# A change to a kernel

A Trainium2 kernel in raw Bass. Each change is traced through the code before it is run; then its result is given, and at the end why.

## The inputs

From the reference program:

~~~python
kernel_name = 'mk_gnn_resnorm_d2_gnn_r16_a52e92'
~~~

The reference program's inputs, by name, type and shape:

~~~text
x: float32 [3125, 256]
src: int32 [103125]
dst: int32 [103125]
edge_weight: float32 [103125]
L0_gnn_W1: float32 [256, 256]
L0_gnn_b1: float32 [256]
L0_gnn_W2: float32 [256, 256]
L0_gnn_b2: float32 [256]
L1_gnn_Wl1: float32 [256, 256]
L1_gnn_Wr1: float32 [256, 256]
L1_gnn_att1: float32 [4, 64]
L1_gnn_b1: float32 [256]
L1_gnn_Wl2: float32 [256, 256]
L1_gnn_Wr2: float32 [256, 256]
L1_gnn_att2: float32 [1, 256]
L1_gnn_b2: float32 [256]
~~~

## The kernel

This version passes the check below. Parts that the changes do not touch are left out, as marked.

~~~python
from contextlib import ExitStack
import numpy as np
import concourse.bass as bass
from concourse import mybir
from concourse.alu_op_type import AluOpType as ALU
ACT = mybir.ActivationFunctionType
AX = mybir.AxisListType
F32 = mybir.dt.float32
F32R = mybir.dt.float32r
BF16 = mybir.dt.bfloat16
I32 = mybir.dt.int32
TN = 125
CH = 256
GR = 5
GPT = TN // GR
BLK = 32
ROW = 256
KP = 17
# ... lines 19 to 32 stand in the diff
    def raised(self, by):
        self.value += by
        return (self, self.value)
class Queues:
    def __init__(self, sem):
        self.lists = {n: [] for n in ("sync", "tensor", "vector", "scalar", "gpsimd")}
        self.done = {n: Counter(sem(f"{n}_done")) for n in ("tensor", "vector", "scalar", "gpsimd")}
    def put(self, engine, fn, after=(), counter=None, by=1):
        token = counter.raised(by) if counter else None
        self.lists[engine].append((fn, [a for a in after if a], counter, by))
        return token
    def pe(self, fn, after=(), last=False):
        return self.put("tensor", fn, after, self.done["tensor"] if last else None)
    def dve(self, fn, after=()):
        return self.put("vector", fn, after, self.done["vector"])
    def act(self, fn, after=()):
        return self.put("scalar", fn, after, self.done["scalar"])
    def pool(self, fn, after=()):
        return self.put("gpsimd", fn, after, self.done["gpsimd"])
    def dma(self, counter, out, in_, after=(), engine="sync"):
        return self.put(engine, lambda e: e.dma_start(out, in_), after, counter, 16)
    def emit(self, engine, e):
        seen = {}
        for fn, after, counter, by in self.lists[engine]:
            for c, value in after:
                if seen.get(c, 0) < value:
                    e.wait_ge(c.handle, value)
                    seen[c] = value
# ... lines 61 to 67 left out
def reach(E, N):
    degree = max(E / N, 1.0)
# ... lines 70 to 73 left out
        for half in range(2):
# ... lines 75 to 88 left out
    NJ = NT // 5
    p = np.arange(128, dtype=np.float32)[:, None]
    R = 5 * KP
# ... lines 92 to 108 left out
    sh, order = np.zeros((128, R), np.float32), np.zeros((128, R), np.float32)
# ... lines 110 to 116 left out
    s2, hm = np.zeros((128, 2 * KP), np.float32), np.zeros((128, 4), np.float32)
# ... lines 118 to 133 left out
    return np.ascontiguousarray(np.concatenate(list(parts.values()), axis=1).astype(np.float32)), where
def gnn_program(nc, A, NT, E, where):
    NJ = NT // 5
    N = NT * TN
    R = 5 * KP
    NROW = NT * KP
    NB = A["first"].shape[1]
    CW = A["dsort"].shape[1] - 1
    NP = NT * KP
    SC = NT * TN
# ... lines 144 to 147 left out
    Q = Queues(sem)
    cnt = lambda name: Counter(sem(name))
# ... lines 150 to 157 left out
    PS = [ctx.enter_context(nc.psum_tensor(f"bank{i}", [128, 512], F32)) for i in range(8)]
    CON = sb("con", [128, A["const"].shape[1]])
    K = lambda name, p=128: CON[0:p, where[name][0]:where[name][1]]
    IOTA = K("iota")[:, 0:TN + 1]
    IDN = K("ident")
# ... lines 163 to 174 left out
    LAST = sb("last", [128, NJ, 2, R])
# ... lines 176 to 181 left out
    t_con = Q.dma(d_con, CON[:], A["const"])
    def loaded(counter, out, in_, after=(), engine="sync"):
        return Q.dma(counter, out, in_, after, engine)
    gcn = ExitStack()
    sg = lambda name, shape, dt=F32: gcn.enter_context(nc.sbuf_tensor(name, shape, dt))
    HP = [sg(f"hp{i}", [TN, NT, CH]) for i in range(2)]
    RING = sg("ring", [128, NRING, SC])
    FLD = sg("fld", [128, NJ, 2, 3, TN])
    early = HP[1][:].rearrange("p t c -> p (t c)")
    GSD = early[:, 0:2 * ROW * NJ].bitcast(I32).rearrange("p (j c) -> p j c", j=NJ)
    GEW = early[:, 2 * ROW * NJ:3 * ROW * NJ].rearrange("p (j c) -> p j c", j=NJ)
    TSD = early[0:R, 3 * ROW * NJ:5 * ROW * NJ].bitcast(I32).rearrange("p (j c) -> p j c", j=NJ)
    XST = [sg(f"xst{i}", [TN, CH]) for i in range(3)]
    OHW = 12
    OHS = sg("ohs", [128, OHW, 2, TN + 1])
    W1S = sg("w1s", [128, 2, CH])
    CNT = sg("cnt", [TN, NJ])
    CNB = sg("cnb", [TN, NJ])
    STF = sg("stf", [TN, NJ])
    STI = sg("sti", [TN, NJ], I32)
    IXF = sg("ixf", [R, NJ])
    IXI = sg("ixi", [R, NJ], I32)
    GF = [sg(f"gf{i}", [TN, ROW]) for i in range(6)]
    KS = [[sg(f"ks{i}_{j}", [TN, ROW]) for i in range(3)] for j in range(2)]
    DEG = sg("deg", [TN, NJ, GR])
    VAL = sg("val", [TN, NJ])
    DGR = sg("dgr", [NT, TN])
    DG = [sg(f"dg{i}", [TN, NT]) for i in range(3)]
    HT = [sg(f"ht{i}", [128, 2, TN]) for i in range(2)]
    ZB = [sg(f"zb{i}", [TN, CH]) for i in range(4)]
    XL = [sg(f"xl{i}", [TN, CH + 4]) for i in range(2)]
    SMALL = [sg(f"small{i}", [TN, 16]) for i in range(2)]
    XRS = [sg(f"xrs{i}", [TN, 2 * CH]) for i in range(2)]
    PF = [XRS[i // 2][0:R, (i % 2) * CH:(i % 2 + 1) * CH] for i in range(4)] + [sg(f"pf{i}", [R, ROW]) for i in range(4, 7)]
    PB = sg("pb", [R, ROW], BF16)
    PM = sg("pm", [R, 772], BF16)
    LF = sg("lf", [R, NJ, ROW])
    FL = [sg(f"fl{i}", [R, NJ]) for i in range(5)]
    CS = sg("cs", [R, NJ, 2])
    CSB = sg("csb", [4, NROW, 2])
    VALT = sg("valt", [R, 2 * NJ])
    CSP = sg("csp", [R, NJ, 2])
    STAT = sg("stat", [128, 4])
    SUMS = sg("sums", [1, 8])
    DSI = RING[:, 1, SC - CW - 1:SC].bitcast(I32)
# ... lines 227 to 300 stand in the diff
    t_w2 = loaded(d_w2, W2S[:], A["W2"].rearrange("(k p) n -> p k n", p=128))
    for l in range(2):
        loaded(d_wl, WL[l][:, :, 0:CH], A[f"Wl{l + 1}"].rearrange("(k p) n -> p k n", p=128))
        t_wl = loaded(d_wl, WR[l][:, :, 0:CH], A[f"Wr{l + 1}"].rearrange("(k p) n -> p k n", p=128))
        loaded(d_at, ATB[l][:], A[f"att{l + 1}"].broadcast_to([128, CH]))
        t_at = loaded(d_at, ATC[l][:], A[f"att{l + 1}c"])
    t_fld = [None] * NJ
    t_deg = [None] * NJ
    t_ksfree = [None, None]
# ... lines 310 to 328 stand in the diff
        for r in range(GR):
            t_deg[j] = Q.dve(lambda e, r=r: e.scalar_tensor_tensor(GF[2][:] if r % 2 else GF[3][:], drel[:], float(r), eww[:], op0=ALU.is_equal, op1=ALU.mult, accum_out=DEG[:, j, r:r + 1]), [t6, t_deg[j]])
        t_fields.append(t_deg[j])
# ... lines 332 to 339 stand in the diff
    t_fldfree = [None]
    ROWS_AT = [LG + 2 * jj for jj in range(NJ)]
    build_banks = (0, 1, 2)
    t_bank = [None] * 3
    t_oh = [None] * OHW
    ring_free = [[] for _ in range(NRING)]
    t_at_tile = [None] * NT
    quart = [(q * 4, min(4, GPT - q * 4)) for q in range((GPT + 3) // 4)]
    slot_no = [0]
    bank_no = [0]
    d_ad = [cnt(f"d_ad{i}") for i in range(NRING)]
    def build_quartet(t, q):
        g0, ng = quart[q]
        bk = bank_no[0] % 3
        bank_no[0] += 1
        bank = PS[build_banks[bk]]
        for gi in range(ng):
            g = t * GPT + g0 + gi
            j, p = g // TN, g % TN
            for half in range(2):
                o = slot_no[0] % OHW
                slot_no[0] += 1
                put = Q.pool if half and (t not in ROWS_AT or q < 3) else Q.dve
                t1 = put(lambda e, j=j, p=p, half=half, o=o: e.tensor_scalar(OHS[:, o, 0, :], IOTA, FLD[:, j, half, 0, p:p + 1], None, op0=ALU.is_equal), [t_fld[j], t_oh[o], t_uns])
                t2 = Q.dve(lambda e, j=j, p=p, half=half, o=o: e.tensor_scalar(OHS[:, o, 1, :], IOTA, FLD[:, j, half, 1, p:p + 1], FLD[:, j, half, 2, p:p + 1], op0=ALU.is_equal, op1=ALU.mult), [t_fld[j], t_oh[o], t_uns])
                tm = Q.pe(lambda e, gi=gi, half=half, o=o, bank=bank: e.matmul(bank[0:TN, gi * TN:(gi + 1) * TN], OHS[:, o, 0, 0:TN], OHS[:, o, 1, 0:TN], start=(half == 0), stop=(half == 1)), [t1, t2, t_bank[bk]], last=True)
                t_oh[o] = tm
# ... lines 367 to 373 stand in the diff
    def apply_part(t, s0, s1, layer, acc, first_after):
        bank = PS[3 + acc]
        tm = None
        for s in range(s0, s1):
            tm = Q.pe(lambda e, s=s: e.matmul(bank[0:TN, 0:CH], RING[0:TN, t % NRING, s * TN:(s + 1) * TN], HP[layer][:, s, :], start=(s == 0), stop=(s == NT - 1)), [t_hp[layer][s]] + first_after, last=(s == NT - 1))
        return tm
    t_z = [None] * 4
    t_ht = [None, None]
    t_pt = [None]
    t_pm = [None]
    def post1_vec(t, tm, acc):
        z, h = ZB[0], ZB[1]
        t1 = Q.dve(lambda e: e.tensor_tensor(z[:], PS[3 + acc][0:TN, 0:CH], HP[0][:, t, :], op=ALU.add), [tm, t_z[0]])
        t_acc[acc] = t1
        t2 = Q.dve(lambda e: e.scalar_tensor_tensor(z[:], z[:], DIS[:, t:t + 1], BB[0][:], op0=ALU.mult, op1=ALU.add), [t1, t_b])
        t3 = Q.dve(lambda e: e.scalar_tensor_tensor(h[:], z[:], 0.01, z[:], op0=ALU.mult, op1=ALU.max), [t2, t_z[1]])
        t_z[0] = t3
        return t3
    def transposes(src, t_src, k):
        for c in range(2):
            tp = Q.pe(lambda e, c=c: e.matmul(PS[5][:, c * TN:(c + 1) * TN], src[:, c * 128:(c + 1) * 128], IDN[0:TN, 0:TN], start=True, stop=True, is_transpose=True), [t_src, t_pt[0]], last=(c == 1))
        te = Q.act(lambda e: e.activation(HT[k][:], PS[5][:, 0:2 * TN].rearrange("p (k n) -> p k n", k=2), ACT.Copy), [tp, t_ht[k]])
        t_pt[0] = te
        return tp, te
    def post1_mm(t, te, k):
        for c in range(2):
            tm = Q.pe(lambda e, c=c: e.matmul(PS[6][0:TN, 0:CH], HT[k][:, c, :], W2S[:, c, :], start=(c == 0), stop=(c == 1)), [te, t_w2, t_pm[0]], last=(c == 1))
        t_ht[k] = tm
        tv = Q.act(lambda e: e.activation(HP[1][:, t, :], PS[6][0:TN, 0:CH], ACT.Copy, scale=DIS[:, t:t + 1]), [tm] + early_read)
        t_pm[0] = tv
        t_hp[1][t] = tv
    def dis_chain():
        d_deg = cnt("d_deg")
        tw = Q.dma(d_deg, DEGD.rearrange("(j p r) -> p j r", j=NJ, p=TN), DEG[:], list(t_deg))
        tr = Q.dma(d_deg, DGR[:], DEGD.rearrange("(t n) -> t n", t=NT), [tw])
        tp = Q.pe(lambda e: e.matmul(PS[7][0:TN, 0:NT], DGR[:], IDN[0:NT, 0:NT], start=True, stop=True, is_transpose=True), [tr, t_fldfree[0]], last=True)
        t1 = Q.dve(lambda e: e.tensor_scalar(DG[0][:], PS[7][0:TN, 0:NT], 1.0, None, op0=ALU.add), [tp])
        t_fldfree[0] = t1
        t2 = Q.dve(lambda e: e.tensor_scalar(DG[1][:], DG[0][:], 0.0, None, op0=ALU.is_gt), [t1])
        t3 = Q.dve(lambda e: e.tensor_tensor(DG[2][:], DG[0][:], DG[1][:], op=ALU.mult), [t2])
        t4 = Q.dve(lambda e: e.scalar_tensor_tensor(DG[0][:], DG[1][:], -1.0, DG[2][:], op0=ALU.mult, op1=ALU.add), [t3])
        t5 = Q.dve(lambda e: e.tensor_scalar(DG[2][:], DG[0][:], 1.0, None, op0=ALU.add), [t4])
        t6 = Q.act(lambda e: e.activation(DG[0][:], DG[2][:], ACT.Sqrt), [t5])
        t7 = Q.dve(lambda e: e.reciprocal(DG[2][:], DG[0][:]), [t6])
        t8 = Q.dve(lambda e: e.tensor_tensor(DIS[:], DG[2][:], DG[1][:], op=ALU.mult), [t7])
        for t in range(NT):
            t_hp[0][t] = Q.act(lambda e, t=t: e.activation(HP[0][:, t, :], HP[0][:, t, :], ACT.Copy, scale=DIS[:, t:t + 1]), [t8, t_raw[t]])
# ... lines 421 to 424 left out
    def rows_of_tiles(jj):
        src, dst = TSD[:, jj, 0:ROW], TSD[:, jj, ROW:2 * ROW]
        df, sf, dl, eq, p1, p2, ge = (x[:, :] for x in PF)
        a = t_pfree[0] + [t_pad]
        t1 = Q.pool(lambda e: e.tensor_copy(df, dst), [t_tsd[jj]] + a)
        t2 = Q.pool(lambda e: e.tensor_copy(sf, src), a)
        t3 = Q.pool(lambda e: e.tensor_scalar(dl, df, K("v125", R)[:, jj:jj + 1], None, op0=ALU.subtract), [t1, t_con])
        t4 = Q.pool(lambda e: e.tensor_tensor(ge[:, 0:ROW - 1], df[:, 1:ROW], df[:, 0:ROW - 1], op=ALU.subtract))
        t5 = Q.pool(lambda e: e.tensor_scalar(p1, df, df[:, 0:1], BIG, op0=ALU.is_equal, op1=ALU.mult))
        t6 = Q.pool(lambda e: e.tensor_scalar(p2, df, df[:, ROW - 1:ROW], BIG, op0=ALU.is_equal, op1=ALU.mult))
        t7 = Q.pool(lambda e: e.tensor_scalar(PB[:], dl, K("win", R), None, op0=ALU.subtract), [t3])
        t8 = Q.pool(lambda e: e.tensor_scalar(eq[:, 0:ROW - 1], ge[:, 0:ROW - 1], 0.0, BIG, op0=ALU.is_equal, op1=ALU.mult), [t4])
# ... lines 437 to 442 left out
        for half in range(2):
# ... lines 444 to 447 left out
        for half in range(2):
# ... lines 449 to 451 left out
        for half in range(2):
# ... lines 453 to 457 left out
        t_fldfree[0] = te2
# ... lines 459 to 461 left out
    def chains_of_rows():
        tp = Q.pe(lambda e: e.matmul(PS[7][0:R, 0:NJ], K("sh85", R), FL[0][:], start=True, stop=True), [t_row[-1], t_fldfree[0]], last=True)
        t1 = Q.dve(lambda e: e.tensor_scalar(FL[2][:], PS[7][0:R, 0:NJ], K("k16", R), None, op0=ALU.add), [tp])
        t2 = Q.dve(lambda e: e.tensor_tensor(FL[3][:], FL[0][:], FL[1][:], op=ALU.is_equal))
        t3 = Q.dve(lambda e: e.tensor_tensor(FL[4][:], FL[2][:], FL[1][:], op=ALU.is_equal), [t1])
        t4 = Q.dve(lambda e: e.tensor_scalar(CS[:, :, 0], FL[3][:], 1.0, BIG, op0=ALU.subtract, op1=ALU.mult), [t2])
        t5 = Q.dve(lambda e: e.tensor_scalar(CS[:, :, 1], FL[4][:], 1.0, BIG, op0=ALU.subtract, op1=ALU.mult), [t3])
        t6 = Q.dve(lambda e: e.tensor_scalar(LF[:, :, ROW - 1], FL[4][:], -1.0, 1.0, op0=ALU.mult, op1=ALU.add), [t3])
        d_cs = cnt("d_cs")
        tq = Q.pe(lambda e: e.matmul(PS[7][0:R, 0:2 * NJ], K("order", R), CS[:].rearrange("p j c -> p (j c)"), start=True, stop=True), [t4, t5, t1], last=True)
        t5b = Q.dve(lambda e: e.tensor_copy(CSP[:].rearrange("p j c -> p (j c)"), PS[7][0:R, 0:2 * NJ]), [tq])
        tw = Q.dma(d_cs, CSD.rearrange("j p c -> p j c"), CSP[:], [t5b])
        tr = Q.dma(d_cs, CSB[:].rearrange("p n c -> p (n c)"), CSD.rearrange("(o j) p c -> o (j p c)", o=1).broadcast_to([4, 2 * NROW]), [tw])
        t_fldfree[0] = t5b
        for jj in range(NJ):
            for half in range(2):
                tq = Q.pe(lambda e, jj=jj, half=half: e.matmul(PS[7][:, half * R:(half + 1) * R], LF[:, jj, half * 128:(half + 1) * 128], IDN[0:R, 0:R], start=True, stop=True, is_transpose=True), [t6, t_fldfree[0]], last=(half == 1))
            t_fldfree[0] = Q.dve(lambda e, jj=jj: e.tensor_copy(LAST[:, jj, :, :], PS[7][:, 0:2 * R].rearrange("p (h n) -> p h n", h=2)), [tq])
        t7 = Q.dve(lambda e: e.memset(CRF[:, 0:1], -BIG))
        t8 = Q.dve(lambda e: e.tensor_copy(CRF[:, 1:1 + NROW], CSB[:, :, 1]), [tr])
        t9 = Q.dve(lambda e: e.tensor_tensor(ARV[:], CSB[:, :, 0], CSB[:, :, 1], op=ALU.add), [tr])
        t10 = Q.dve(lambda e: e.tensor_tensor(AFW[:], CSB[:, :, 0], CRF[:, 0:NROW], op=ALU.add), [t7, t8])
        return t10
    def verdict():
        t1 = Q.dve(lambda e: e.tensor_reduce(STAT[0:TN, 0:1], VAL[:], axis=AX.X, op=ALU.add), [t_fields[-1], t_stat])
        t2 = Q.dve(lambda e: e.tensor_reduce(STAT[0:R, 1:2], VALT[:], axis=AX.X, op=ALU.add), t_pfree[1])
        tp = Q.pe(lambda e: e.matmul(PS[7][0:1, 0:3], K("ones"), STAT[:, 0:3], start=True, stop=True), [t1, t2, t_uns, t_fldfree[0]], last=True)
        t3 = Q.dve(lambda e: e.tensor_scalar(SUMS[:, 0:2], PS[7][0:1, 0:2], float(E), None, op0=ALU.not_equal), [tp])
        t4 = Q.dve(lambda e: e.tensor_scalar(SUMS[:, 2:3], PS[7][0:1, 2:3], 0.0, None, op0=ALU.not_equal))
        t5 = Q.dve(lambda e: e.tensor_reduce(SUMS[:, 4:5], SUMS[:, 0:3], axis=AX.X, op=ALU.max), [t3, t4])
        t_fldfree[0] = t4
        return Q.dve(lambda e: e.tensor_copy(FLAG[:, 0:1], SUMS[:, 4:5]), [t5])
    def attention_weights():
        prev = []
        for l in range(2):
            H = HS[l]
            t0 = Q.dve(lambda e, l=l: e.memset(AZ[l][:], 0.0))
            for half in range(2):
                if H == 1:
                    t = Q.dve(lambda e, l=l, half=half: e.tensor_scalar(AZ[l][:, half, 4:5], ATC[l][:, half:half + 1], 0.4, None, op0=ALU.mult), [t0, t_at])
                else:
                    t = Q.dve(lambda e, l=l, half=half: e.tensor_scalar(AZ[l][:, half, 4 + 10 * half:4 + 10 * half + 6:5], K("mb"), ATC[l][:, half:half + 1], 0.4, op0=ALU.mult, op1=ALU.mult), [t0, t_at, t_con])
            for W in (WL[l], WR[l]):
                at = ATB[l][:].unsqueeze(1).broadcast_to([128, 2, CH])
                t1 = Q.dve(lambda e, W=W, at=at: e.tensor_tensor(ATW[0][:], W[:, :, 0:CH], at, op=ALU.mult), [t_wl, t_at] + prev)
                t2 = Q.dve(lambda e, H=H: e.tensor_reduce(ATR[:, :, 0:H], ATW[0][:].rearrange("p k (h c) -> p k h c", h=H), axis=AX.X, op=ALU.add), [t1] + prev)
                t3 = Q.dve(lambda e, W=W, H=H: e.tensor_scalar(W[:, :, CH:CH + H], ATR[:, :, 0:H], 0.6, None, op0=ALU.mult), [t2])
                prev = [t3]
            t4 = Q.dve(lambda e, l=l: e.tensor_scalar(ATB[l][:], ATB[l][:], 0.4, None, op0=ALU.mult), prev)
            prev = [t4, t]
        return prev
# ... lines 513 to 525 stand in the diff
    parts = [round(i * NT / len(quart)) for i in range(len(quart) + 1)]
    for it in range(NT + LG + 2):
        ta = it - LG
# ... lines 529 to 534 stand in the diff
                t_z[1], t_te = transposes(ZB[1], t_h, ta % 2)
            if q == 5 and ta - 1 in last1:
                post1_mm(ta - 1, t_te, ta % 2)
            if 0 <= ta < NT:
                tm = apply_part(ta, parts[q], parts[q + 1], 0, ta % 2, [t_at_tile[ta], t_acc[ta % 2]])
        if it < NT:
            r = it % NRING
            stored[r] = Q.dma(d_ad[r], AD[it], RING[0:TN, r, :], [t_at_tile[it]])
# ... lines 543 to 555 stand in the diff
            columns_of_tiles(ROWS_AT.index(it - 1), *rows)
        if it == ROWS_AT[-1] + 2:
            early_read.append(t_row[-1])
            t_chain = chains_of_rows()
            t_flag = verdict()
    order = list(range(NT - NRING, NT)) + list(range(NT - NRING))
    slot = {t: t % NRING for t in order[:NRING]}
    for i in range(NRING, NT):
        slot[order[i]] = slot[order[i - NRING]]
    t_in = {t: t_at_tile[t] for t in order[:NRING]}
# ... lines 566 to 572 stand in the diff
    t_xro = [{}, {}]
    t_xl, t_xrs = [None, None], [None, None]
    def norm(y, t_y, yc, out, sm, t_sum, free, sq):
        t1 = Q.dve(lambda e: e.tensor_scalar(sm[:, 1:2], sm[:, 0:1], -1.0 / CH, None, op0=ALU.mult), [t_sum])
        t2 = Q.dve(lambda e: e.tensor_scalar(yc, y, sm[:, 1:2], None, op0=ALU.add), [t1, t_y])
        t3 = Q.act(lambda e: e.activation(sq, yc, ACT.Square, accum_out=sm[:, 2:3]), [t2])
        t4 = Q.dve(lambda e: e.tensor_scalar(sm[:, 3:4], sm[:, 2:3], 1.0 / CH, EPS, op0=ALU.mult, op1=ALU.add), [t3])
        t5 = Q.act(lambda e: e.activation(sm[:, 4:5], sm[:, 3:4], ACT.Sqrt), [t4])
        t6 = Q.dve(lambda e: e.reciprocal(sm[:, 5:6], sm[:, 4:5]), [t5])
        return Q.dve(lambda e: e.tensor_scalar(out, yc, sm[:, 5:6], None, op0=ALU.mult), [t6] + free)
    def post2_vec(i, t, tm):
        acc, b = i % 2, i % 3
        sm = SMALL[i % 2]
        z, y, yc, x1 = (ZB[k][:] for k in range(4))
        tl = t_xs[i]
        t1 = Q.dve(lambda e: e.tensor_tensor(z, PS[3 + acc][0:TN, 0:CH], HP[1][:, t, :], op=ALU.add), [tm, t_z[0]])
        t_acc[acc] = t1
        t2 = Q.dve(lambda e: e.scalar_tensor_tensor(y, z, DIS[:, t:t + 1], BB[1][:], op0=ALU.mult, op1=ALU.add), [t1, t_z[1]])
        t3 = Q.dve(lambda e: e.scalar_tensor_tensor(z, y, 1.0, XST[b][:], op0=ALU.mult, op1=ALU.add, accum_out=sm[:, 0:1]), [t2, tl, t_sm[i % 2]])
        t_xsfree[b] = t3
        t4 = norm(z, t3, yc, x1, sm, t3, [t_z[3], t_x1read[0]], y)
# ... lines 594 to 597 left out
    def tables(l, t, k, t_ht_ready, HTk, M1, M2, XLk, XRk, free1, free2, w, cols):
        H = HS[l]
        for c in range(2):
            tm1 = Q.pe(lambda e, c=c: e.matmul(M1[0:TN, 0:CH + H], HTk[:, c, :], WL[l][:, c, :], start=(c == 0), stop=(c == 1)), [t_ht_ready] + t_attw + free1, last=(c == 1))
        ta = Q.act(lambda e: e.activation(XLk[:, 0:CH + H], M1[0:TN, 0:CH + H], ACT.Copy), [tm1, t_xl[k]] + t_lsf[k])
        td = Q.dma(d_tab[l][k], TAB[l][t * TN:(t + 1) * TN, :], XLk[:, 0:CH + H], [ta])
        t_xl[k] = td
        t_tab[l].append(td)
        yield ta
        for c in range(2):
            tm2 = Q.pe(lambda e, c=c: e.matmul(M2[0:TN, 0:CH + H], HTk[:, c, :], WR[l][:, c, :], start=(c == 0), stop=(c == 1)), free2, last=(c == 1))
        t_ht[k] = tm2
        th = Q.act(lambda e: e.activation(XRk[:, 0:CH].bitcast(F32R), M2[0:TN, 0:CH], ACT.Copy), [tm2, t_xrs[k]])
        th2 = Q.act(lambda e: e.activation(ARN[l][:, t, :], M2[0:TN, CH:CH + H], ACT.Copy))
        yield th2
        tl = Q.dve(lambda e: e.tensor_tensor(XRk[:, CH:2 * CH].bitcast(F32R), M2[0:TN, 0:CH], XRk[:, 0:CH], op=ALU.subtract), [th2])
# ... lines 614 to 616 left out
        t1 = Q.dve(lambda e: e.tensor_tensor(w[0], M2[0:TN, 0:CH], XLk[:, 0:CH], op=ALU.add), [ta] + cols)
        t2 = Q.dve(lambda e: e.tensor_tensor(LSF[l][:, t, :], M2[0:TN, CH:CH + H], XLk[:, CH:CH + H], op=ALU.add))
        yield t2
        ta2 = Q.act(lambda e: e.activation(w[1], w[0], ACT.Abs), [t1] + cols)
        t3 = Q.dve(lambda e: e.tensor_tensor(w[0], w[1], ATB[l][0:TN, :], op=ALU.mult), [ta2])
        t4 = Q.dve(lambda e: e.tensor_reduce(w[2][:, 0:H], w[0].rearrange("p (h c) -> p h c", h=H), axis=AX.X, op=ALU.add), [t3] + cols)
        t5 = Q.dve(lambda e: e.tensor_tensor(LSF[l][:, t, :], LSF[l][:, t, :], w[2][:, 0:H], op=ALU.add), [t4, t2])
# ... lines 624 to 631 left out
    prev = None
# ... lines 633 to 738 left out
    def attention(l, tab_ready, xr_ready):
# ... lines 740 to 804 left out
        def logits(c):
# ... lines 806 to 817 left out
            if n == NCH - 1:
                tl = linear(t, t * KP + KP - 1)
                for a in range(2):
                    tm = Q.pe(lambda e, a=a: e.matmul(bank[:, a * 128:(a + 1) * 128], ALB[:, a, :], IDN, start=False, stop=(a == 1), is_transpose=True, skip_group_check=True), [tl], last=(a == 1))
                t_alb[0] = tm
            return tm
        def softmax_rows(t, tl, it):
# ... lines 825 to 827 left out
            bank = PS[LBK[b]]
# ... lines 829 to 832 left out
            def s1():
                t1 = Q.dve(lambda e: e.tensor_tensor_scan(F1[:], F[:, 0:ROW], Lrow, -BIG, op0=ALU.add, op1=ALU.max), [tl, t_m3[t], st1[0]])
                t2 = Q.dve(lambda e: e.tensor_tensor_scan(F2[:, ::-1], F[:, ROW:0:-1], F1[:, ::-1], -BIG, op0=ALU.add, op1=ALU.max), [t1, st1[0]])
                st["g"] = t2
                st["sg"] = Q.dve(lambda e: e.tensor_tensor(SGM[:].rearrange("p (x k) -> p x k", x=2), S2.rearrange("p (x k) -> p x k", x=2), F2[:, 0:ROW:ROW - 1].unsqueeze(2).broadcast_to([128, 2, KP]), op=ALU.mult), [t2, st1[0]])
            def s2():
                chp = bank[0:H, ROW:ROW + 2 * KP]
                tp = Q.pe(lambda e: e.matmul(chp, K("hm")[:, 0:H], SGM[:], start=True, stop=True), [st["sg"]], last=True)
                row = slice(t * KP, (t + 1) * KP)
                t1 = Q.dve(lambda e: e.tensor_tensor_scan(VW[0:H, KP:2 * KP], AFW[0:H, row], chp[:, KP:2 * KP], -BIG, op0=ALU.add, op1=ALU.max), [tp, t_chain])
                t2 = Q.dve(lambda e: e.tensor_tensor_scan(VW[0:H, 0:KP][:, ::-1], ARV[0:H, row][:, ::-1], chp[:, 0:KP][:, ::-1], -BIG, op0=ALU.add, op1=ALU.max))
                t3 = Q.dve(lambda e: e.tensor_tensor(CC[0:H, 1, 1:KP], VW[0:H, KP:2 * KP - 1], CRF[0:H, t * KP + 1:(t + 1) * KP], op=ALU.add), [t1, t_cc0, st2[0]])
                st["cc"] = Q.dve(lambda e: e.tensor_tensor(CC[0:H, 0, 0:KP - 1], VW[0:H, 1:KP], CRF[0:H, t * KP + 1:(t + 1) * KP], op=ALU.add), [t2])
            def s3():
                exp_ = bank[:, ROW + 64:ROW + 64 + 2 * KP]
                tp = Q.pe(lambda e: e.matmul(exp_, K("hmt", 4)[0:H, :], CC[0:H, :, :].rearrange("p x k -> p (x k)"), start=True, stop=True), [st["cc"]], last=True)
                st2[0] = tp
                t1 = Q.dve(lambda e: e.tensor_tensor(SGM[:], exp_, S2, op=ALU.mult), [tp])
                t2 = Q.dve(lambda e: e.tensor_reduce(CRL[:], SGM[:].rearrange("p (x k) -> p x k", x=2), axis=AX.X, op=ALU.add), [t1])
                t3 = Q.dve(lambda e: e.scalar_tensor_tensor(F1[:], Pm, CRL[:, 1:2], F2[:], op0=ALU.add, op1=ALU.max), [t2])
                t4 = Q.dve(lambda e: e.scalar_tensor_tensor(F3[:], Sm, CRL[:, 0:1], F1[:], op0=ALU.add, op1=ALU.max), [t3, st3[0]])
                t_m3free[b] = t4
                t5 = Q.dve(lambda e: e.tensor_tensor(F2[:], Lrow, F3[:], op=ALU.subtract), [t4])
                st["e"] = Q.act(lambda e: e.activation(EX[:], F2[:], ACT.Exp), [t5, st3[0]])
                st1[0] = st["e"]
            def s4():
                for x, src in ((0, EX), (1, F3)):
                    for a in range(2):
                        tp = Q.pe(lambda e, x=x, a=a, src=src: e.matmul(bank[:, (2 * x + a) * 128:(2 * x + a + 1) * 128], src[:, a * 128:(a + 1) * 128], IDN, start=True, stop=True, is_transpose=True), [st["e"]], last=(x == 1 and a == 1))
                st3[0] = tp
                for a in range(2):
                    v = bank[:, a * 128:(a + 1) * 128].rearrange("p (g x) -> p g x", g=4)[:, :, 0:20].rearrange("p g (h k) -> p g h k", k=5)[:, :, 0:H, 0:4]
                    out = GV[:, r0:r0 + 16, a, CH:CH + H].rearrange("p (k g) h -> p g h k", g=4)
                    t1 = Q.dve(lambda e, out=out, v=v: e.tensor_copy(out, v), [tp])
                v = bank[:, 0:256].rearrange("p (a n) -> p a n", a=2)[:, :, 4:4 + 5 * H:5]
                t_ex[t] = Q.dve(lambda e: e.tensor_copy(GV[:, r0 + 16, :, CH:CH + H], v), [tp])
            def s5():
                for a in range(2):
                    v = bank[:, 256 + a * 128:256 + (a + 1) * 128].rearrange("p (g x) -> p g x", g=4)[:, :, 0:20].rearrange("p g (h k) -> p g h k", k=5)[:, :, 0:H, 0:4]
                    out = GV[:, r0:r0 + 16, a, CH + H:CH + 2 * H].rearrange("p (k g) h -> p g h k", g=4)
                    last = LAST[:, j, a, c0:c0 + 16].rearrange("p (k g) -> p g k", g=4).unsqueeze(2).broadcast_to([128, 4, H, 4])
                    t1 = Q.dve(lambda e, out=out, v=v, last=last: e.tensor_tensor(out, v, last, op=ALU.mult), [t_ex[t]])
# ... lines 875 to 881 stand in the diff
            r = q % RP
            j, c = place(t, i)
            t_scaled[q] = []
            for a in range(2):
                o = oh_no[0] % NOH
                oh_no[0] += 1
                b0, b1 = blocks[2 * i + a]
                w = (b1 - b0 + 1) * BL
                Q.dve(lambda e, a=a, o=o, b0=b0, w=w: e.tensor_scalar(OH[o][:, 0:w], K("iota")[:, b0 * BL:b0 * BL + w], DLS[:, j, a, c:c + 1], None, op0=ALU.is_equal), [t_oh2[o]])
                rows = GV[:, r, a, 0:CH]
                if H == 1:
                    t2 = Q.dve(lambda e, a=a, rows=rows: e.tensor_scalar(rows, rows, GV[:, r, a, CH:CH + 1], None, op0=ALU.mult), [t_ex[t]])
                else:
                    rv = rows.rearrange("p (h c) -> p h c", h=H)
                    t2 = Q.dve(lambda e, a=a, rv=rv: e.tensor_tensor(rv, rv, GV[:, r, a, CH:CH + H].unsqueeze(2).broadcast_to([128, H, C]), op=ALU.mult), [t_ex[t]])
                t_scaled[q].append((o, t2))
        seen_block = {}
        def sums(c):
# ... lines 900 to 902 left out
            for i in range(a_, b_):
                for a in range(2):
                    b0, b1 = blocks[2 * i + a]
                    for blk in range(b0, b1 + 1):
                        todo[blk].append((i, a, blk - b0))
            later = {blk for m in range(n + 1, NCH) for i in range(*CHUNKS[m]) for a in range(2) for blk in range(blocks[2 * i + a][0], blocks[2 * i + a][1] + 1)}
            count = sum(len(x) for x in todo)
            first = [t_scaled[t * KP + b_ - 1][1][1]] + (t_aggfree[t % 2] if n == 0 else [])
            while any(todo):
                for blk in range(4):
                    if not todo[blk]:
                        continue
                    i, a, s = todo[blk].pop(0)
# ... lines 916 to 918 left out
                    start = seen_block.setdefault((t, blk), True)
                    seen_block[(t, blk)] = False
                    stop = not todo[blk] and blk not in later
                    tm = Q.pe(lambda e, o=o, s=s, r=r, a=a, blk=blk, start=start, stop=stop: e.matmul(PS[AGG[t % 2]][blk * BL:(blk + 1) * BL, 0:GW], OH[o][:, s * BL:(s + 1) * BL], GV[:, r, a, 0:GW], start=start, stop=stop, skip_group_check=True), first, last=(count == 0))
                    first = []
# ... lines 924 to 929 left out
        def finish(t, tm, it):
# ... lines 931 to 988 left out
            else:
# ... lines 990 to 992 left out
                def f3():
# ... lines 994 to 996 left out
                    t3 = Q.dve(lambda e: e.tensor_scalar(yc[:, n, :], o2, sm[:, 49:50], None, op0=ALU.add), [t2] + t_ycfree[y])
                    t4 = Q.act(lambda e: e.activation(o3, yc[:, n, :], ACT.Square, accum_out=SSQ[y][:, 0, n:n + 1]), [t3])
                    t_o[0] = t_o[1] = t_o[2] = t4
                    t_smfree[b].append(t3)
                    st["n"] = t4
                    t_aggfree[b] = [st["a"]]
                def f4():
                    if n == NG5 - 1 or t == NT - 1:
# ... lines 1005 to 1007 left out
                        t3 = Q.dve(lambda e: e.reciprocal(SSQ[y][:, 1, 0:w], SSQ[y][:, 2, 0:w]), [t2])
                        for i in range(w):
                            t4 = Q.dve(lambda e, i=i: e.tensor_scalar(yc[:, i, :], yc[:, i, :], SSQ[y][:, 1, i:i + 1], None, op0=ALU.mult), [t3])
                        t0 = t - n
                        td = Q.dma(d_out[y], A["out"][t0 * TN:(t + 1) * TN, :].rearrange("(t p) c -> p t c", p=TN), yc[:, 0:w, :], [t4])
                        t_ycfree[y] = [td]
                steps = (f0, f1, f2, f3, f4)
            for n_, f in enumerate(steps):
                at(it + 1 + n_, f)
        t_wfree2 = []
        LEAD = RP - LAGC - 6
# ... lines 1019 to 1026 left out
        due = {}
        it = 0
        while it < NP + LAGC + 8 or sched:
            if it < NP:
                t, i = it // KP, it % KP
                if i == 2 and t + 1 < NT:
                    load_windows(t + 1)
                if i == 9 and t + 1 < NT:
                    load_masks(t + 1)
                n = chunk_of[i]
                c = t * NCH + n
                if i == CHUNKS[n][0] + 1 and c + 1 < NT * NCH:
                    onehot_t(c + 1)
                    if c + 1 + NOT < NT * NCH:
# ... lines 1041 to 1047 stand in the diff
                f()
            if 0 <= it - LAGC < NP:
                scale(it - LAGC)
            for c in due.pop(it, []):
# ... lines 1052 to 1058 stand in the diff
                    finish(x // KP, tm, it)
            if it + LEAD < NP:
                gather(it + LEAD)
            it += 1
    attention(0, t_tab[0], t_xro[0])
    attention(1, t_tab[1], t_xro[1])
    ended = [(Q.done[n], Q.done[n].value) for n in Q.done] + [(c, c.value) for c in d_out + d_tab[1] + d_xr[1]]
    for n in Q.lists:
        Q.put(n, None, ended)
    gat.close()
    W = {"2": W2S, "l0": WL[0], "r0": WR[0], "l1": WL[1], "r1": WR[1]}
    return ctx, Q, FLAG, general_path(nc, ctx, sem, A, NT, E, PS, IOTA, IDN, K("pidx", TN), W, BB, DIS)
class Serial:
    ENGINES = ("sync", "tensor", "vector", "scalar", "gpsimd")
# ... lines 1073 to 1076 left out
    def once(self, *steps):
        self.rounds.append((None, steps))
    def loop(self, count, *steps):
        self.rounds.append((count, steps))
    def run(self, name, e, steps, i):
        at = gathered = 0
        for engine, fns in steps:
            if engine == name:
                if at:
                    e.wait_ge(self.chain, at)
                for f in fns:
                    ins = f(e, i)
                    if engine == "sync":
                        ins.then_inc(self.chain, 16)
                if engine == "gpsimd":
# ... lines 1092 to 1095 left out
                elif engine != "sync":
                    ins.then_inc(self.chain, 1)
            at += 16 * len(fns) if engine == "sync" else 1
# ... lines 1099 to 1119 left out
def general_path(nc, ctx, sem, A, NT, E, PS, IOTA, IDN, PIDX, W, BB, DIS):
    N = NT * TN
# ... lines 1122 to 1126 left out
    S = Serial(sem)
    off = lambda ap: bass.IndirectOffsetOnAxis(ap=ap, axis=0)
# ... lines 1129 to 1144 left out
    GR, GX, GW_ = sb("gr", [128, CH + 4]), sb("gx", [128, CH]), sb("gw", [128, CH])
# ... lines 1146 to 1256 left out
        tmp = TMP[:, 0:CK * H * 128].rearrange("p (r h e) -> p r h e", r=CK, h=H)
# ... lines 1258 to 1303 left out
    N = NT * TN
# ... lines 1305 to 1330 left out
    ctx, Q, FLAG, general = gnn_program(nc, A, NT, E, where)
# ... lines 1332 to 1347 left out
    NT, E = a["x"].shape[0] // TN, a["src"].shape[0]
# ... lines 1349 to 1360 left out
    A = {k[3:]: nc.dram_tensor(k, v.shape, mybir.dt.from_np(v.dtype), kind="ExternalInput").ap() for k, v in arrays.items()}
# ... lines 1362 to 1365 left out
~~~

## The check

Each version is built for the chip and then run in the instruction-level simulator with its race detector on. The run must end, and the outputs must be finite and agree with the reference within bounds. A version can fail by a data race, a semaphore race, a deadlock, NaN or inf, wrong values, a read of memory that it has not written, or a refusal by the build. The simulator fills memory that was never written with NaN and refuses most reads of bytes that still belong to an earlier tile.

## Change 1, to the kernel above

~~~diff
--- before.py
+++ after.py
@@ -19,14 +19,17 @@
 BIG = 2.0 ** 100
 MAGIC = 12582912.0
 EPS = 1.0e-5
-LG = 2
+LG = 1
+DIS_AT = 2
+ATTW_AT = 3
+XBLK_AT = (10, 18)
 NRING = 4
 RP = 2 * KP
 BL = 32
 WIN = 62
 WINS = (0, 31, 63)
 CHUNKS = ((0, 4), (4, 8), (8, 12), (12, KP))
-LAGC = 24
+LAGC = 22
 class Counter:
     def __init__(self, handle):
         self.handle, self.value = handle, 0
@@ -227,74 +230,66 @@
     ATW = [sg("atw0", [128, 2, CH])]
     ATR = sg("atr", [128, 2, 4])
     ring_flat = RING[:].rearrange("p r c -> p (r c)")
-    FIRST = HP[1][:].rearrange("p t c -> p (t c)")[:, 0:NB]
-    FIRSTI = ring_flat[0:TN, 0:NB].bitcast(I32)
-    d_sort = cnt("d_sort")
-    d_first, d_w1, d_w2, d_b, d_wl, d_at = (cnt(n) for n in ("d_first", "d_w1", "d_w2", "d_b", "d_wl", "d_at"))
-    t_first = loaded(d_first, FIRSTI, A["first"][0:1, :].broadcast_to([TN, NB]), engine="scalar")
-    t_w1 = loaded(d_w1, W1S[:], A["W1"].rearrange("(k p) n -> p k n", p=128), engine="scalar")
-    t_dsi = loaded(d_sort, DSI, A["dsort"], engine="scalar")
-    d_x = [cnt(f"d_x{i}") for i in range(3)]
-    xTv = ring_flat[:, (NRING - 2) * SC:(NRING - 2) * SC + 2 * N].rearrange("p (k n) -> p k n", k=2)
-    t_cvt = Q.dve(lambda e: e.tensor_copy(FIRST, FIRSTI), [t_first])
+    FIRST = ring_flat[0:TN, 0:NB].bitcast(I32)
+    d_first, d_sort, d_w1, d_w2, d_b, d_wl, d_at = (cnt(n) for n in ("d_first", "d_sort", "d_w1", "d_w2", "d_b", "d_wl", "d_at"))
+    t_first = loaded(d_first, FIRST, A["first"][0:1, :].broadcast_to([TN, NB]), engine="scalar")
+    t_w1 = loaded(d_w1, W1S[:], A["W1"].rearrange("(k p) n -> p k n", p=128))
+    d_x = [cnt(f"d_x{i}") for i in range(NJ)]
+    t_xin = [loaded(d_x[j], HP[0][:, 5 * j:5 * j + 5, :], A["x"][5 * j * TN:5 * (j + 1) * TN, :].rearrange("(t p) c -> p t c", p=TN), [t_first]) for j in range(NJ)]
+    t_dsi = loaded(d_sort, DSI, A["dsort"])
     junk = OHS[:].rearrange("p a b c -> p (a b c)").bitcast(BF16)
     junk_act = FLD[:].rearrange("p j h f n -> p (j h f n)").bitcast(BF16)
-    t_cnt, t_sti = None, []
     t_nv = Q.dve(lambda e: e.tensor_scalar(CNB[:], K("v5", TN), -1.0, 0.5, op0=ALU.mult, op1=ALU.add), [t_con])
-    for j in range(NJ):
-        if j % 2 == 0:
-            t_cnt = Q.dve(lambda e, j=j: e.tensor_scalar(junk[0:TN, 0:NB], FIRST, K("v5", TN)[:, j:j + 1], None, op0=ALU.is_lt, op1=ALU.add, accum_out=CNT[:, j:j + 1]), [t_cvt, t_con, t_cnt])
-            t_stf = Q.dve(lambda e, j=j: e.tensor_scalar(STF[:, j:j + 1], CNT[:, j:j + 1], -1.0, 0.0, op0=ALU.add, op1=ALU.max), [t_cnt])
-            t_sti.append(Q.dve(lambda e, j=j: e.tensor_copy(STI[:, j:j + 1], STF[:, j:j + 1]), [t_stf]))
-        else:
-            t_cnta = Q.act(lambda e, j=j: e.activation(junk_act[0:TN, 0:NB], FIRST, ACT.Sign, bias=CNB[:, j:j + 1], accum_out=CNT[:, j:j + 1]), [t_cvt, t_nv] + ([t_cnta] if j > 1 else []))
-            t_sti.append(None)
+    t_cnt, t_cnta, t_sti = None, None, [None] * NJ
     for j in range(1, NJ, 2):
-        t_1 = Q.dve(lambda e, j=j: e.tensor_scalar(STF[:, j:j + 1], CNT[:, j:j + 1], -0.5, NB / 2 - 1.0, op0=ALU.mult, op1=ALU.add), [t_cnta])
-        t_stf = Q.dve(lambda e, j=j: e.tensor_scalar(STF[:, j:j + 1], STF[:, j:j + 1], 0.0, None, op0=ALU.max), [t_1])
+        t_cnta = Q.act(lambda e, j=j: e.activation(junk_act[0:TN, 0:NB], FIRST, ACT.Sign, bias=CNB[:, j:j + 1], accum_out=CNT[:, j:j + 1]), [t_first, t_nv, t_cnta])
+        t_sti[j] = t_cnta
+    for j in range(0, NJ, 2):
+        t_cnt = Q.dve(lambda e, j=j: e.tensor_scalar(junk[0:TN, 0:NB], FIRST, K("v5", TN)[:, j:j + 1], None, op0=ALU.is_lt, op1=ALU.add, accum_out=CNT[:, j:j + 1]), [t_first, t_con, t_cnt])
+        t_stf = Q.dve(lambda e, j=j: e.tensor_scalar(STF[:, j:j + 1], CNT[:, j:j + 1], -1.0, 0.0, op0=ALU.add, op1=ALU.max), [t_cnt])
         t_sti[j] = Q.dve(lambda e, j=j: e.tensor_copy(STI[:, j:j + 1], STF[:, j:j + 1]), [t_stf])
-    if NJ == 1:
-        t_cnta = t_cvt
-    t_stat = Q.dve(lambda e: e.memset(STAT[:], 0.0))
-    t_uns = Q.dve(lambda e: e.scalar_tensor_tensor(junk[:, 0:CW], DSI[:, 0:CW], 0.0, DSI[:, 1:CW + 1], op0=ALU.add, op1=ALU.is_gt, accum_out=STAT[:, 2:3]), [t_dsi, t_stat, t_cnt])
+        if j + 1 < NJ:
+            t_1 = Q.dve(lambda e, j=j + 1: e.tensor_scalar(STF[:, j:j + 1], CNT[:, j:j + 1], -0.5, NB / 2 - 1.0, op0=ALU.mult, op1=ALU.add), [t_sti[j + 1]])
+            t_stf = Q.dve(lambda e, j=j + 1: e.tensor_scalar(STF[:, j:j + 1], STF[:, j:j + 1], 0.0, None, op0=ALU.max), [t_1])
+            t_sti[j + 1] = Q.dve(lambda e, j=j + 1: e.tensor_copy(STI[:, j:j + 1], STF[:, j:j + 1]), [t_stf])
+    t_counted = [t_cnt, t_cnta]
     off = lambda ap: bass.IndirectOffsetOnAxis(ap=ap, axis=0)
     d_gsd, d_gew, d_tsd = ([cnt(f"{n}{j}") for j in range(NJ)] for n in ("d_gsd", "d_gew", "d_tsd"))
     t_gsd = []
     for j in range(NJ):
-        t_1 = Q.put("gpsimd", lambda e, j=j: e.indirect_dma_start(out=GSD[:, j, :], out_offset=None, in_=A["sd"], in_offset=off(STI[:, j:j + 1])), [t_sti[j], t_cvt, t_cnt, t_cnta], d_gsd[j], 16)
+        t_1 = Q.put("gpsimd", lambda e, j=j: e.indirect_dma_start(out=GSD[:, j, :], out_offset=None, in_=A["sd"], in_offset=off(STI[:, j:j + 1])), [t_sti[j]], d_gsd[j], 16)
         t_2 = Q.put("gpsimd", lambda e, j=j: e.indirect_dma_start(out=GEW[:, j, :], out_offset=None, in_=A["ew"], in_offset=off(STI[:, j:j + 1])), [], d_gew[j], 16)
         t_gsd.append([t_1, t_2])
-    t_xload, t_xt_read = [None] * 3, [None] * 3
-    t_xw = []
-    t_ptfree = [None, None]
-    t_xtw = []
-    for t in range(NT):
-        b = t % 3
-        tl = loaded(d_x[b], XST[b][:], A["x"][t * TN:(t + 1) * TN, :], [t_xt_read[b]])
-        bank = PS[5 + t % 2]
-        Q.pe(lambda e, b=b, bank=bank: e.matmul(bank[:, 0:TN], XST[b][:, 0:128], IDN[0:TN, 0:TN], start=True, stop=True, is_transpose=True), [tl, t_con, t_ptfree[t % 2]])
-        tt = Q.pe(lambda e, b=b, bank=bank: e.matmul(bank[:, TN:2 * TN], XST[b][:, 128:256], IDN[0:TN, 0:TN], start=True, stop=True, is_transpose=True), last=True)
-        t_xt_read[b] = tt
-        te = Q.act(lambda e, t=t, bank=bank: e.activation(xTv[:, :, t * TN:(t + 1) * TN], bank[:, 0:2 * TN].rearrange("p (k n) -> p k n", k=2), ACT.Copy), [tt])
-        t_ptfree[t % 2] = te
-        t_xtw.append(te)
-    t_hpfree = [None] * 2
+    t_blk = []
+    def source_blocks(j):
+        b = XST[j % 2][:]
+        Q.act(lambda e: e.activation(b, GSD[:, j, 0:ROW], ACT.Copy, scale=1.0 / TN, bias=0.5 / TN - 0.5), t_gsd[j] + [t_blkfree[j % 2]])
+        t_1 = (Q.done["scalar"], Q.done["scalar"].value)
+        t_2 = Q.act(lambda e: e.activation(b, b, ACT.Copy, bias=MAGIC), [t_1])
+        t_blk.append(Q.act(lambda e: e.activation(b, b, ACT.Copy, bias=-MAGIC), [t_2]))
+    t_blkfree = [None, None]
+    xTv = ring_flat[:, (NRING - 2) * SC:(NRING - 2) * SC + 2 * N].rearrange("p (k n) -> p k n", k=2)
+    t_ptfree, t_hpfree = [None, None], [None, None]
     t_hp = [[None] * NT for _ in range(2)]
-    t_raw = []
-    for t in range(NT):
-        bank = PS[3 + t % 2]
-        Q.pe(lambda e, t=t, bank=bank: e.matmul(bank[0:TN, 0:CH], xTv[:, 0, t * TN:(t + 1) * TN], W1S[:, 0, :], start=True, stop=False), [t_xtw[t], t_w1, t_hpfree[t % 2]])
-        tm = Q.pe(lambda e, t=t, bank=bank: e.matmul(bank[0:TN, 0:CH], xTv[:, 1, t * TN:(t + 1) * TN], W1S[:, 1, :], start=False, stop=True), last=True)
-        te = Q.act(lambda e, t=t, bank=bank: e.activation(HP[0][:, t, :], bank[0:TN, 0:CH], ACT.Copy), [tm])
-        t_hpfree[t % 2] = te
-        t_raw.append(te)
+    t_raw, t_xtw = [], []
+    for t in range(NT + 1):
+        if t < NT:
+            bank = PS[5 + t % 2]
+            for c in range(2):
+                tt = Q.pe(lambda e, t=t, c=c, bank=bank: e.matmul(bank[:, c * TN:(c + 1) * TN], HP[0][:, t, c * 128:(c + 1) * 128], IDN[0:TN, 0:TN], start=True, stop=True, is_transpose=True), [t_xin[t // 5], t_con, t_ptfree[t % 2]], last=(c == 1))
+            t_ptfree[t % 2] = Q.act(lambda e, t=t, bank=bank: e.activation(xTv[:, :, t * TN:(t + 1) * TN], bank[:, 0:2 * TN].rearrange("p (k n) -> p k n", k=2), ACT.Copy), [tt])
+            t_xtw.append(t_ptfree[t % 2])
+        if t:
+            u = t - 1
+            bank = PS[3 + u % 2]
+            for c in range(2):
+                tm = Q.pe(lambda e, u=u, c=c, bank=bank: e.matmul(bank[0:TN, 0:CH], xTv[:, c, u * TN:(u + 1) * TN], W1S[:, c, :], start=(c == 0), stop=(c == 1)), [t_xtw[u], t_w1, t_hpfree[u % 2]], last=(c == 1))
+            t_hpfree[u % 2] = Q.act(lambda e, u=u, bank=bank: e.activation(HP[0][:, u, :], bank[0:TN, 0:CH], ACT.Copy), [tm])
+            t_raw.append(t_hpfree[u % 2])
+        for j in range(min(2, NJ)):
+            if t == min(XBLK_AT[j], NT):
+                source_blocks(j)
     t_xt_done = t_raw[-1]
-    t_ixp = Q.pe(lambda e: e.matmul(PS[7][0:R, 0:NJ], K("sel85", TN), STF[:], start=True, stop=True), [t_stf, t_con], last=True)
-    t_ixf = Q.dve(lambda e: e.tensor_scalar(IXF[:], PS[7][0:R, 0:NJ], K("k8", R), None, op0=ALU.add), [t_ixp])
-    t_tsd = []
-    t_ixi = Q.dve(lambda e: e.tensor_copy(IXI[:], IXF[:]), [t_ixf])
-    for j in range(NJ):
-        t_tsd.append(Q.put("gpsimd", lambda e, j=j: e.indirect_dma_start(out=TSD[:, j, :], out_offset=None, in_=A["sd"], in_offset=off(IXI[:, j:j + 1])), [t_ixi], d_tsd[j], 16))
     t_b = None
     for i, n in enumerate(("b1", "b2", "b3", "b4")):
         t_b = loaded(d_b, BB[i][:], A[n].broadcast_to([TN, CH]))
@@ -310,19 +305,18 @@
     def fields(j):
         src, dst, ew = GSD[:, j, 0:ROW], GSD[:, j, ROW:2 * ROW], GEW[:, j, :]
         slo, key, eww = KS[j % 2]
-        drel, blk, ge, tmp, one, blk2 = (g[:] for g in GF)
+        drel, ge, one = (GF[i][:] for i in (0, 2, 4))
+        blk = XST[j % 2][:]
         prev = [t_fields[-1]] if t_fields else []
         t1 = Q.dve(lambda e: e.tensor_scalar(drel, dst, K("v5", TN)[:, j:j + 1], None, op0=ALU.subtract), t_gsd[j] + [t_con] + prev)
-        t2 = Q.dve(lambda e: e.tensor_scalar(blk, src, 1.0 / TN, 0.5 / TN - 0.5, op0=ALU.mult, op1=ALU.add), prev)
+        t7 = Q.dve(lambda e: e.scalar_tensor_tensor(slo[:], blk, -float(TN), src, op0=ALU.mult, op1=ALU.add), [t_blk[j], t_ksfree[j % 2]])
         t4 = Q.dve(lambda e: e.tensor_scalar(ge, drel, 0.0, None, op0=ALU.is_ge), [t1])
-        t2b = Q.dve(lambda e: e.tensor_scalar(tmp, blk, MAGIC, None, op0=ALU.add), [t2])
+        t8 = Q.dve(lambda e: e.scalar_tensor_tensor(key[:], blk, float(GR), drel, op0=ALU.mult, op1=ALU.add))
+        t_blkfree[j % 2] = t8
         t5 = Q.dve(lambda e: e.scalar_tensor_tensor(one, drel, float(GR), ge, op0=ALU.is_lt, op1=ALU.mult, accum_out=VAL[:, j:j + 1]), [t4])
-        t3 = Q.dve(lambda e: e.tensor_scalar(blk2, tmp, MAGIC, None, op0=ALU.subtract), [t2b])
-        t6 = Q.dve(lambda e: e.tensor_tensor(eww[:], one, ew, op=ALU.mult), [t5, t_ksfree[j % 2]])
-        t7 = Q.dve(lambda e: e.scalar_tensor_tensor(slo[:], blk2, -float(TN), src, op0=ALU.mult, op1=ALU.add), [t3])
-        t8 = Q.dve(lambda e: e.scalar_tensor_tensor(key[:], blk2, float(GR), drel, op0=ALU.mult, op1=ALU.add), [t3])
-        t_fields.append(t8)
-        return t6, t7, t8
+        t6 = Q.dve(lambda e: e.tensor_tensor(eww[:], one, ew, op=ALU.mult), [t5])
+        t_fields.append(t6)
+        return t6, t7, t6
     t_fields = []
     def degrees(j, t6):
         eww, drel = KS[j % 2][2], GF[0]
@@ -332,8 +326,7 @@
     def field_transposes(j, t8):
         for half in range(2):
             for f in range(3):
-                tp = Q.pe(lambda e, f=f, half=half: e.matmul(PS[7][:, f * TN:(f + 1) * TN], KS[j % 2][f][:, half * 128:(half + 1) * 128], IDN[0:TN, 0:TN], start=True, stop=True, is_transpose=True), [t8, t_ixf, t_fldfree[0]], last=(f == 2))
-            order = (0, 1, 2)
+                tp = Q.pe(lambda e, f=f, half=half: e.matmul(PS[7][:, f * TN:(f + 1) * TN], KS[j % 2][f][:, half * 128:(half + 1) * 128], IDN[0:TN, 0:TN], start=True, stop=True, is_transpose=True), [t8, t_fldfree[0]], last=(f == 2))
             t_fldfree[0] = Q.act(lambda e, half=half: e.activation(FLD[:, j, half, :, :], PS[7][:, 0:3 * TN].rearrange("p (f n) -> p f n", f=3), ACT.Copy), [tp])
         t_fld[j] = t_fldfree[0]
         t_ksfree[j % 2] = tp
@@ -367,7 +360,7 @@
         r = t % NRING
         dst = RING[0:TN, r, :].rearrange("p (s g d) -> p g s d", s=NT, g=GPT)[:, g0:g0 + ng, :, :]
         src = bank[0:TN, 0:ng * TN].rearrange("p (g c) -> p g c", g=ng)[:, :, 0:NT * GR].rearrange("p g (s d) -> p g s d", d=GR)
-        alias = [[t_cvt], [t_uns], [t_xt_done], [t_xt_done]][r]
+        alias = [t_counted, t_counted + [t_uns], [t_xt_done], [t_xt_done]][r]
         t_at_tile[t] = Q.act(lambda e: e.activation(dst, src, ACT.Copy), [tm] + ring_free[r] + alias)
         t_bank[bk] = t_at_tile[t]
     t_acc = [None, None]
@@ -513,13 +506,20 @@
     PX = GF[5]
     t_pm0 = Q.pool(lambda e: e.memset(PM[:], 0.0))
     t_pad = Q.dma(d_rows, M3D[NROW:NROW + 3, :], PM[0:3, :], [t_pm0])
-    pending = list(range(NJ))
-    def prepare(j):
+    for j in range(NJ):
         t6, _, t8 = fields(j)
         degrees(j, t6)
         field_transposes(j, t8)
         early_read.append(t_deg[j])
-    prepare(pending.pop(0))
+        if j + 2 < NJ:
+            source_blocks(j + 2)
+    t_stat = Q.dve(lambda e: e.memset(STAT[:], 0.0))
+    t_uns = Q.dve(lambda e: e.scalar_tensor_tensor(junk[:, 0:CW], DSI[:, 0:CW], 0.0, DSI[:, 1:CW + 1], op0=ALU.add, op1=ALU.is_gt, accum_out=STAT[:, 2:3]), [t_dsi, t_stat, t_cnt])
+    t_ixp = Q.pe(lambda e: e.matmul(PS[7][0:R, 0:NJ], K("sel85", TN), STF[:], start=True, stop=True), [t_stf, t_con, t_fldfree[0]], last=True)
+    t_ixf = Q.dve(lambda e: e.tensor_scalar(IXF[:], PS[7][0:R, 0:NJ], K("k8", R), None, op0=ALU.add), [t_ixp])
+    t_fldfree[0] = t_ixf
+    t_ixi = Q.dve(lambda e: e.tensor_copy(IXI[:], IXF[:]), [t_ixf])
+    t_tsd = []
     stored = [None] * NRING
     last1 = {}
     t_rows_ready = []
@@ -529,6 +529,8 @@
         for q in range(len(quart)):
             if it < NT:
                 build_quartet(it, q)
+            if it == 0 and q == DIS_AT:
+                dis_chain()
             if q == 1 and ta - 1 in last1:
                 t_h = post1_vec(ta - 1, last1[ta - 1], (ta - 1) % 2)
             if q == 3 and ta - 1 in last1:
@@ -543,13 +545,11 @@
         if 0 <= ta < NT:
             ring_free[ta % NRING] = [tm, stored[ta % NRING]]
             last1[ta] = tm
-        if it < LG:
-            for j in (pending if it == LG - 1 else pending[:1]):
-                prepare(j)
-            pending = [] if it == LG - 1 else pending[1:]
-        if it == LG - 1:
-            dis_chain()
+        if it == ATTW_AT:
             t_attw = attention_weights()
+        if it == 0:
+            for j in range(NJ):
+                t_tsd.append(Q.put("gpsimd", lambda e, j=j: e.indirect_dma_start(out=TSD[:, j, :], out_offset=None, in_=A["sd"], in_offset=off(IXI[:, j:j + 1])), [t_ixi], d_tsd[j], 16))
         if it in ROWS_AT:
             rows = rows_of_tiles(ROWS_AT.index(it))
         if it - 1 in ROWS_AT:
@@ -566,7 +566,7 @@
     d_xs = [cnt(f"d_xs{i}") for i in range(3)]
     d_xo, d_tab = [cnt(f"d_xo{i}") for i in range(2)], [[cnt(f"d_tab{l}{i}") for i in range(2)] for l in range(2)]
     d_xr = [[cnt(f"d_xro{l}{i}") for i in range(2)] for l in range(2)]
-    t_xsfree = [t_xt_read[i] for i in range(3)]
+    t_xsfree = [t_blkfree[0], t_blkfree[1], None]
     t_sm = [None, None]
     t_x1 = {}
     t_tab = [[], []]
@@ -875,7 +875,7 @@
                 v = bank[:, 256:512].rearrange("p (a n) -> p a n", a=2)[:, :, 4:4 + 5 * H:5]
                 last = LAST[:, j, :, c0 + 16].unsqueeze(2).broadcast_to([128, 2, H])
                 t_lfree[b] = t_ex[t] = Q.dve(lambda e: e.tensor_tensor(GV[:, r0 + 16, :, CH + H:CH + 2 * H], v, last, op=ALU.mult), [t_ex[t]])
-            for n, f in enumerate((s1, s2, s3, s4, s5)):
+            for n, f in ((0, s1), (0, s2), (1, s3), (2, s4), (2, s5)):
                 at(it + n, f)
         def scale(q):
             t, i = q // KP, q % KP
@@ -1041,7 +1041,7 @@
                         load_targets(c + 1 + NOT)
                 expand(it)
                 if i == CHUNKS[n][1] - 1:
-                    due.setdefault(it + 2, []).append(c)
+                    due.setdefault(it + 1, []).append(c)
             if it >= LAGC - 2 and (it - LAGC + 2) % KP == 0 and (it - LAGC + 2) // KP < NT:
                 load_self((it - LAGC + 2) // KP)
             for f in sched.pop(it, []):
@@ -1052,7 +1052,7 @@
                 tl = logits(c)
                 if c % NCH == NCH - 1:
                     softmax_rows(c // NCH, tl, it + 1)
-            x = it - LAGC - 1
+            x = it - LAGC - 2
             if 0 <= x < NP and x % KP in [b - 1 for _, b in CHUNKS]:
                 tm = sums(x // KP * NCH + chunk_of[x % KP])
                 if x % KP == KP - 1:
~~~

### Trace

1. Hunks in order.
 - Constants: LG 2→1; DIS_AT, ATTW_AT, XBLK_AT new; LAGC 24→22.
 - Front: FIRST stays int32 at the start of RING; x loads go into HP[0] with NJ semaphores; t_uns and the TSD gathers move out; new source_blocks runs on ScalarE through XST[0..1]; transposes (PS[5], PS[6]) and W1 matmuls (PS[3], PS[4]) are interleaved.
 - fields: blk is read from XST. field_transposes loses its t_ixf wait.
 - Ring alias list: t_counted replaces t_cvt.
 - All fields run before the loop, then t_stat, t_uns and t_ixp/t_ixf/t_ixi.
 - dis_chain is at it 0, q 2; attention_weights at it 3; TSD gathers at the end of it 0.
 - t_xsfree comes from t_blkfree.
 - Softmax steps go from five slots to three; logits due +1; sums at it-LAGC-2.

2. FIRST. `FIRST = ring_flat[0:TN, 0:NB].bitcast(I32)` is written by a scalar-queue DMA and read by the Sign activations and the is_lt ops, all waiting on t_first. Int32 inputs are converted to fp32 by the engine. Do ring writes come too early? `alias = [t_counted, t_counted + [t_uns], ...]` holds the last DVE count and the last ScalarE count. Each queue's counter rises once per instruction, so the last token covers the earlier ones. Slots 2 and 3 wait for t_xt_done. Closed.

3. The gathers drop t_cvt, t_cnt and t_cnta. They write GSD and GEW in HP[1]. The old FIRST lay there; the new one does not, so the dropped waits guarded nothing that remains. STI[:, j] is waited through t_sti[j]. For j = 0, t_sti[0] is set; then t_1 for column 1 waits t_sti[1], at that point the ScalarE token, before it is replaced. With NJ odd, `if j + 1 < NJ` skips the missing column. t_stf at the end is the latest STF write. Closed.

4. x in HP[0]. Chunk j covers tiles 5j..5j+4 with its own semaphore d_x[j]. At t=0 PE transposes HP[0][:, 0, :] into PS[5] after t_xin[0]; ScalarE copies to xTv. At t=1 bank 6 is filled, then u=0 uses PS[3] and ScalarE overwrites HP[0][:, 0, :] after tm. tm waits t_xtw[0], which waits tt, so the transposed source has been read. At t=NT only u=NT-1 runs. Reuse of each bank waits t_ptfree or t_hpfree. No gap.

5. source_blocks. The first Copy reads int32 GSD after t_gsd; the second and third wait for the preceding token. `t_1 = (Q.done["scalar"], Q.done["scalar"].value)` is exactly the first op's token. Each stores fp32, so adding and subtracting MAGIC still rounds. j=0 and 1 run in the t loop, j+2 after fields(j), where t_blkfree[j % 2] is already t8. t_blk is appended in order 0,1,2,3,4, so t_blk[j] names the right block. t7 waits t_blk[j] and t_ksfree.

6. Missing waits inside fields? t8 reads drel with no list, but t4, earlier on the same queue, waited t1. key is protected by t7's t_ksfree wait. t6 writes eww, also after it. The transposes wait t6's DVE count, which includes t7 and t8. ge in GF[2] and degrees' use of it are parted by prev, which is t_deg. The junk_act writes in FLD precede t_blk on ScalarE and so precede the FLD copies. This hazard was real in shape but is ordered through t_blk.

7. PS[7]. t_ixp now waits t_fldfree and then sets it to t_ixf; dis_chain waits that. The first field transpose is the first use of the bank. t_uns writes junk in OHS after t_cnt, and every one-hot write waits t_uns. The bank has a single chain of owners.

8. Loop with LG=1. It 0: build tile 0; dis_chain after quartet 2 sets all t_hp[0]. It 1: apply tile 0 reads t_hp[0][s] and t_at_tile[0], both set. PS[3] is first taken after t_hp[0][0], a ScalarE count later than every t_raw. Tile 4 reuses slot 0 at it 4; ring_free[0] was set at it 1. ROWS_AT = 1, 3, ...; t_tsd is filled at the end of it 0. Every wait names a token created earlier in the program, so no cycle of waits forms.

9. HP[1] overwrites. post1_mm(t) writes tile t at it = t+2. GSD and GEW fill tiles below 3NJ; early_read has all t_deg, and the source_blocks reads are on ScalarE itself, before t_deg. TSD starts at tile 3NJ, written at it 3NJ+2; t_row[-1] joins early_read at ROWS_AT[-1]+2 = 2NJ+1. That is earlier for every NJ. XST reuse by layer 2 waits t_blkfree; XST[2] has no earlier user. Closed by these two lists.

10. Attention timing. Tile t's last logits run at 17t+17; s1 and s2 at 17t+18, s3 at +19, s4 and s5 at +20. scale of its first row is at 17t+22, after t_ex[t] is set. In one iteration s2 follows s1 and s5 follows s4 in list order, with st["sg"], st["cc"], st["e"] and t_ex set before use.

11. GV ring, RP=34. LEAD = 34-22-6 = 6. gather of q runs at it = q-6 and takes the slot of q-34. Worst case is the first row of the five-row chunk: q'=12 is summed when x=16, at it 40; gather of q=46 is also at it 40. In the loop body sums precedes gather, so it fits with no slack. s4 and s5 of tile t write their columns at 17t+20, after the sums of tile t-2 at 17t+6. Exact fit, not a fault.

12. One-hot ring OH. scale takes two slots per row; sums frees them. At sums with x=16, scale has reached row 18, so rows 12..18 are live: 14 slots, where the earlier lag needed 12. NOH is in left-out lines, as are gather's semaphores for six rows in flight. Neither can be settled here. The loop bound NP+LAGC+8 still covers x = NP-1 at it NP+23.

13. Weighing. No printed line gives a fault. The riskiest new access is gather into the slot summed in the same iteration, closed by `gather(it + LEAD)` standing after the sums block. The remaining doubt is NOH below 14, which would let scale overwrite a one-hot before its matmul and give wrong values. The forecast is a pass.

Verdict before the run: it passes the check (chance of passing: 70 in 100).

### Result

The version passed the check.

## Why change 1 passed

A near version failed with a data race:

~~~text
PsumBankConflict: PSUM bank conflict (core 0): Activation READ(bank7) and the earlier PE WRITE(bank7) both use PSUM bank 7, partitions 0-31, and nothing orders them: the earlier instruction is PE instruction #101 and engine Activation is only synchronized with PE instructions through #100.
Prior Instruction I-2261 :  PE Matmult wait:S[vector_done]>=22 out=[dt.float32@bank7_set:[[512, 128], [1, 125]]] in=[dt.float32@con_set+128:[[699, 125], [1, 125]], dt.float32@ks0_0_set:[[256, 125], [1, 128]]] start_tensor_calc=True stop_tensor_calc=True is_transpose=True tile_size=(128, 128) tile_position=(0, 0) 
[cut]
~~~

From that version to this one:

~~~diff
--- before.py
+++ after.py
@@ -328,5 +328,5 @@
             for f in range(3):
                 tp = Q.pe(lambda e, f=f, half=half: e.matmul(PS[7][:, f * TN:(f + 1) * TN], KS[j % 2][f][:, half * 128:(half + 1) * 128], IDN[0:TN, 0:TN], start=True, stop=True, is_transpose=True), [t8, t_fldfree[0]], last=(f == 2))
-                t_fldfree[0] = Q.act(lambda e, half=half: e.activation(FLD[:, j, half, :, :], PS[7][:, 0:3 * TN].rearrange("p (f n) -> p f n", f=3), ACT.Copy), [tp])
+            t_fldfree[0] = Q.act(lambda e, half=half: e.activation(FLD[:, j, half, :, :], PS[7][:, 0:3 * TN].rearrange("p (f n) -> p f n", f=3), ACT.Copy), [tp])
         t_fld[j] = t_fldfree[0]
         t_ksfree[j % 2] = tp
~~~

`field_transposes` is the place where the near version broke. The loop `for f in range(3)` sends three transposes into `PS[7]`. `pe` gives a token only for the last: `self.done["tensor"] if last else None`, with `last=(f == 2)`. `put` then drops an empty token: `[a for a in after if a]`.

In the passing version the activation into `FLD` stands after the f loop, so its `[tp]` holds the token of the third transpose. That count covers all three, because matmuls complete in program order, as the Trainium skill states on its TensorE page.

In the near version the activation stands inside the loop. At f=0 `tp` is None, so the ScalarE copy has no wait on that matmul. The message names the pair. PE instruction #101 writes bank 7, columns 0 to 124, from `ks0_0`, so it is the f=0 transpose. Activation reads bank 7, synchronized only through #100.

The rule that decides it is in the message: two engines on one PSUM bank and the same partitions need an order. The Trainium skill's PSUM page says the chip raises an error for this and does not stall.

With t_ixf removed from the transposes, `t_fldfree[0]` alone hands on the bank; `t_ixp` now waits on it, and `t_fldfree[0] = t_ixf` then hands the bank to `dis_chain`.

The trace in hindsight. Step 7 came nearest to the place: it checked that bank 7 passes from owner to owner. It did not check that the copy into `FLD` waits for the third transpose, which the near version shows to be the fragile point.

Step 2 is false in "Each queue's counter rises once per instruction". The tensor counter rises only for instructions with `last`, so one of the three transposes per half raises it. DMAs on the scalar and gpsimd queues raise their own counters. The DVE and ScalarE compute tokens used there do behave as claimed.

The recounts hold: LEAD 6, row 12 summed and row 46 gathered at it 40, and 14 live one-hot slots against 12.

Step 12 rested on left-out lines. The pass settles its doubts about `NOH` and the gather semaphores for this run.

To carry over. When a copy out of PSUM follows a loop of matmuls of which only the last returns a token, check that the copy is outside the loop and waits on that last token, since an empty token here silently becomes no wait.
